# A change to a kernel

A Trainium2 kernel in raw Bass. Each change is traced through the code before it is run; then its result is given, and at the end why.

## The inputs

From the reference program:

~~~python
kernel_name = 'mk_gnn_ffn_d2_gnn_r16_7f3113'
~~~

The reference program's inputs, by name, type and shape:

~~~text
x: float32 [6250, 256]
src: int32 [106250]
dst: int32 [106250]
edge_attr_64: float32 [106250, 64]
L0_gnn_Wq: float32 [256, 256]
L0_gnn_bq: float32 [256]
L0_gnn_Wk: float32 [256, 256]
L0_gnn_bk: float32 [256]
L0_gnn_Wv: float32 [256, 256]
L0_gnn_bv: float32 [256]
L0_gnn_Wskip: float32 [256, 256]
L0_gnn_bskip: float32 [256]
L0_gnn_Wgate: float32 [1, 768]
L0_gnn_bgate: float32 [1]
L0_gnn_ln_w: float32 [256]
L0_gnn_ln_b: float32 [256]
L0_gnn_prelu_a: float32 []
L0_ffn_W_gat: float32 [256, 16]
L0_ffn_att_src: float32 [4, 4]
L0_ffn_att_dst: float32 [4, 4]
L0_ffn_b_gat: float32 [16]
L0_ffn_ln_gamma: float32 [16]
L0_ffn_ln_beta: float32 [16]
L0_ffn_W1: float32 [4, 256, 512]
L0_ffn_b1: float32 [4, 512]
L0_ffn_W2: float32 [4, 512, 256]
L0_ffn_b2: float32 [4, 256]
L0_ffn_edge_index: int32 [2, 65536]
L1_gnn_W: float32 [256, 256]
L1_gnn_W_e: float32 [64, 256]
L1_gnn_att_src: float32 [8, 32]
L1_gnn_att_dst: float32 [8, 32]
L1_gnn_att_edge: float32 [8, 32]
L1_gnn_bias: float32 [256]
L1_gnn_gamma: float32 [256]
L1_gnn_beta: float32 [256]
L1_ffn_Wr: float32 [256, 8]
L1_ffn_br: float32 [8]
L1_ffn_W1: float32 [8, 256, 256]
L1_ffn_b1: float32 [8, 256]
L1_ffn_g1: float32 [8, 256]
L1_ffn_be1: float32 [8, 256]
L1_ffn_m1: float32 [8, 256]
L1_ffn_v1: float32 [8, 256]
L1_ffn_W2: float32 [8, 256, 256]
L1_ffn_b2: float32 [8, 256]
L1_ffn_g2: float32 [8, 256]
L1_ffn_be2: float32 [8, 256]
L1_ffn_m2: float32 [8, 256]
L1_ffn_v2: float32 [8, 256]
L1_ffn_Wo: float32 [8, 256, 256]
L1_ffn_bo: float32 [8, 256]
~~~

## The kernel

This version passes the check below. Parts that the changes do not touch are left out, as marked.

~~~python
from contextlib import ExitStack
import numpy as np
import concourse.bass as bass
from concourse import mybir
F32 = mybir.dt.float32
BF16 = mybir.dt.bfloat16
I32 = mybir.dt.int32
ALU = mybir.AluOpType
ACT = mybir.ActivationFunctionType
AX = mybir.AxisListType.X
P = 128
N = 6250
D = 256
NODE_TILES = -(-N // P)
# ... lines 15 to 24 left out
U = 4
# ... lines 26 to 44 left out
R = 16
# ... lines 46 to 52 left out
        self.eng, self.sem = eng, sem
        self.before, self.per, self.turn, self.here = 0, 0, 0, 0
# ... lines 55 to 61 left out
    def done(self, ins):
        self.here += 1
        ins.then_inc(self.sem, 1)
        self.eng.wait_ge(self.sem, self.before + self.per * self.turn + self.here)
# ... lines 66 to 70 left out
        for sem in self.sems:
            self.nc.gpsimd.sem_clear(sem)
            self.nc.release_semaphore(sem)
    def sb(self, name, shape, dt=F32):
        return self.ctx.enter_context(self.nc.sbuf_tensor(f"{self.name}_{name}", shape, dt))
# ... lines 76 to 79 left out
    def sem(self, name):
        self.sems.append(self.nc.alloc_semaphore(f"{self.name}_{name}"))
        return self.sems[-1]
def bcast_rows(ap, n):
    return ap.partition_broadcast(n)
def stage_constants(nc, T, K, x0_in):
    with ExitStack() as ctx:
# ... lines 87 to 97 left out
        def _(pool):
            pool.iota(frow_i[:, :], pattern=[[1, P]], base=0, channel_multiplier=0).then_inc(made, 1)
            pool.iota(pcol_i[:, :], pattern=[[1, 1]], base=0, channel_multiplier=1).then_inc(made, 1)
# ... lines 101 to 128 left out
class GraphPlan:
# ... lines 130 to 156 left out
        self.loaded = s.sem("loaded")
# ... lines 158 to 164 left out
    def number(self, pool):
        pool.iota(self.num_i[:, :], pattern=[[P, self.num_i.shape[1]]], base=0, channel_multiplier=1).then_inc(self.iotas, 1)
        pool.iota(self.srow_i[:, :].rearrange("p (r k) -> p r k", k=2), pattern=[[1, self.L.blocks * P // 2], [0, 2]], base=0,
# ... lines 168 to 241 left out
class GraphTables:
# ... lines 243 to 256 left out
        self.link = s.sb("link", [ROUNDS, 2 * R])
# ... lines 258 to 343 left out
    def stops(self, dve, link, K):
# ... lines 345 to 350 left out
        link.done(dve.tensor_reduce(self.count[:, :], self.later[:, :], AX, ALU.add))
# ... lines 352 to 361 left out
def stage_sort(nc, T, K, places, plan):
    B = 8
    RING = 4
    TURNS = HOP_TILES // B
    NT = NODE_TILES
    with ExitStack() as ctx:
# ... lines 368 to 396 left out
        loaded = s.sem("loaded")
# ... lines 398 to 427 left out
        def _(dve):
# ... lines 429 to 483 left out
            with dve.Fori(0, TURNS // RING) as i:
                link.loop(i, RING * 4)
                for r in range(RING):
# ... lines 487 to 493 left out
                    link.done(dve.tensor_reduce(pos[:, :], picked[:, :, :], AX, ALU.add))
# ... lines 495 to 568 left out
        def _(pool):
            plan.number(pool)
            pool.iota(loop_i[:, :], pattern=[[P, NT]], base=0, channel_multiplier=1).then_inc(iota_done, 1)
# ... lines 572 to 629 left out
        loaded = s.sem("loaded")
# ... lines 631 to 645 left out
def stage_schedule(nc, T, K, L):
    B, W = L.blocks, L.blocks * P
    with ExitStack() as ctx:
# ... lines 649 to 678 left out
        loaded = s.sem("loaded")
# ... lines 680 to 698 left out
        def _(pool):
            pool.iota(num_i[:, :], pattern=[[P, num_i.shape[1]]], base=0, channel_multiplier=1).then_inc(iotas, 1)
            pool.iota(srow_i[:, :].rearrange("p (r k) -> p r k", k=2), pattern=[[1, W // 2], [0, 2]], base=0, channel_multiplier=0).then_inc(iotas, 1)
# ... lines 702 to 814 left out
    def vector(self, dve, link, c, x=None, out=None):
# ... lines 816 to 878 left out
    H, C = 4, 64
# ... lines 880 to 890 left out
        loaded = s.sem("loaded")
# ... lines 892 to 1013 left out
def stage_l0_edges(nc, T, K):
    L, H, C = GRAPH, 4, 64
# ... lines 1016 to 1019 left out
    NT = NODE_TILES
    B4 = R // U
    NB = 12
    HB = 3
# ... lines 1024 to 1026 left out
    BATCHES = ROUNDS * B4
    AS = 4
    FIRST = 2 * RS + 3
    assert LOOP * B4 % NB == 0 and LOOP * B4 % HB == 0 and ROUNDS == 2 + LOOP * TIMES + 2
    with ExitStack() as ctx:
# ... lines 1032 to 1038 left out
        spread = s.sb("spread", [P, 2, B4 // 2, U * P], BF16)
        hot_t = s.sb("hot_t", [P, HB, U * P])
        apart = s.sb("apart", [P, 2, U, P], BF16)
        hot = s.sb("hot", [P, B4, U, P])
# ... lines 1043 to 1080 left out
        loaded = s.sem("loaded")
# ... lines 1082 to 1118 left out
        def slot(p, b):
            return (B4 * p + b) % NB
# ... lines 1121 to 1128 left out
        def _(sp):
# ... lines 1130 to 1134 left out
            def spread_rows(p, h):
# ... lines 1136 to 1138 left out
                sp.dma_start(spread[:, h, :, :], rel_flat[bass.ds(half * (R // 2 * P), R // 2 * P)].rearrange("(b e) -> b e", b=B4 // 2)
# ... lines 1140 to 1174 left out
        def _(pool):
            pool.iota(lane_i[:, :], pattern=[[0, 2]], base=0, channel_multiplier=1).then_inc(iotas, 1)
            pool.iota(cols_i[:, :], pattern=[[1, P]], base=0, channel_multiplier=0).then_inc(iotas, 1)
# ... lines 1178 to 1186 left out
        def _(act):
            def make_hot_t(p, at, b):
                m = p * B4 + b
                k = (at * B4 + b) % HB
# ... lines 1191 to 1193 left out
                act.activation(hot_t[:, k, :], spread[:, b // 2, b % 2, :], ACT.Abs, bias=K["minus_col"][:, 0:1]).then_inc(rows_apart, 1)
                act.wait_ge(rows_apart, m + 1)
                act.activation(hot_t[:, k, :], hot_t[:, k, :], ACT.Relu, scale=-1.0, bias=K["ones"][:, 0:1]).then_inc(hot_t_ready, 1)
# ... lines 1197 to 1200 left out
            def make_hot(p, b):
                m = p * B4 + b
                act.wait_ge(apart_ready, m + 1)
                if not isinstance(p, int) or p:
                    act.wait_ge(summed, 2 * (m - B4) + 2)
# ... lines 1206 to 1237 left out
            for b in range(B4 + 3):
                make_hot_t(b // B4, b // B4, b % B4)
# ... lines 1240 to 1249 left out
        def _(dve):
# ... lines 1251 to 1270 left out
            def score(p, at, b, k, turn):
                m = p * B4 + b
# ... lines 1273 to 1277 left out
                dve.tensor_reduce(one[:, at % LOOP, b * U * H:(b + 1) * U * H].rearrange("p (u h) -> p u h", h=H),
                                  q.rearrange("p u (h c) -> p u h c", h=H), AX, ALU.add).then_inc(one_ready, 1)
# ... lines 1280 to 1300 left out
            def differences(p):
# ... lines 1302 to 1304 left out
                dve.tensor_reduce(mine[:, :], picked[:, :, :].rearrange("p r k -> p k r"), AX, ALU.add).then_inc(mine_ready, 1)
# ... lines 1306 to 1336 left out
            def round_(p, at, turn, ahead, now_, behind, two_behind):
# ... lines 1338 to 1340 left out
                def score_of(b):
                    if ahead:
                        score(p + 1, at + 1, b, slot(at + 1, b), turn + (B4 * (at + 1) + b) // NB)
# ... lines 1344 to 1371 left out
            for b in range(B4):
# ... lines 1373 to 1387 left out
        def _(pe):
# ... lines 1389 to 1391 left out
            def expand(p, at, b, tile):
                m = p * B4 + b
# ... lines 1394 to 1396 left out
                for u in range(U):
                    mm = pe.matmul(pk[:, b % 2, u * D:(u + 1) * D], hot_t[:, (at * B4 + b) % HB, u * P:(u + 1) * P],
                                   keys[:, bass.ds(tile[u // 2], 1), :], start=True, stop=True)
                mm.then_inc(expanded, 1)
            def sums(p, at, b, k, *stops):
                m = p * B4 + b
# ... lines 1403 to 1412 left out
            def turn_scores(p, at):
                pe.wait_ge(one_ready, B4 * (p + 1))
# ... lines 1415 to 1421 left out
            def turn_weights(p):
                pe.wait_ge(fade_mat_ready, p + 1)
                if not isinstance(p, int) or p:
                    pe.wait_ge(rhs_ready, B4 * p)
# ... lines 1426 to 1428 left out
            def round_(p, at, two_ahead, ahead, now_, behind):
# ... lines 1430 to 1432 left out
                def expand_of(n):
                    if ahead if n < B4 else two_ahead:
                        expand(p + 1 + n // B4, at + 1 + n // B4, n % B4, tile[2 * n - 2:2 * n])
# ... lines 1436 to 1456 left out
            for m in range(B4 + 1):
                expand(m // B4, m // B4, m % B4, tile[2 * m:2 * m + 2])
# ... lines 1459 to 1468 left out
    B, S = L.blocks, L.steps
# ... lines 1470 to 1493 left out
        loaded = s.sem("loaded")
# ... lines 1495 to 1654 left out
def split_in_three(dve, link, whole, parts):
    for k in range(2):
        link.done(dve.tensor_copy(parts[k], whole))
        link.done(dve.tensor_tensor(whole, whole, parts[k], ALU.subtract))
    return dve.tensor_copy(parts[2], whole)
class EdgeScores:
    L, H, A = GRAPH, 8, 64
    TILES = 8
    RING = 8
# ... lines 1664 to 1669 left out
        A, H = self.A, self.H
# ... lines 1671 to 1695 left out
    def vector(self, dve, link, T):
        A, H = self.A, self.H
# ... lines 1698 to 1700 left out
        for k in range(2):
            dve.tensor_reduce(self.ve[k * A:(k + 1) * A, k * H:(k + 1) * H],
                              self.we[k * A:(k + 1) * A, :].rearrange("p (h c) -> p h c", h=H), AX, ALU.add).then_inc(self.ve_ready, 1)
# ... lines 1704 to 1739 left out
def stage_l0_finish_and_hop_project(nc, T, K):
    H, W = 4, D
    V = W // H + 1
    E = EdgeScores
    with ExitStack() as ctx:
# ... lines 1745 to 1766 left out
        loaded = [s.sem("loaded0"), s.sem("loaded1")]
# ... lines 1768 to 1783 left out
        h_to_dst = hs.sb("to_dst", [P, NODE_TILES, H])
        h_loaded = hs.sem("loaded")
# ... lines 1786 to 1863 left out
        def _(dve):
# ... lines 1865 to 1869 left out
            def finish(c, h, turn):
# ... lines 1871 to 1881 left out
                dve.tensor_reduce(z[:, :], t1[:, :, :], AX, ALU.add).then_inc(z_ready, 1)
# ... lines 1883 to 1908 left out
            def hop_rows(c):
# ... lines 1910 to 1917 left out
                dve.tensor_reduce(h_row[:, :, HW:HW + H], h_t1[:, 0, :, :].rearrange("p (t h) e -> p t h e", t=TPC), AX, ALU.add
                                  ).then_inc(row_ready, 1)
                dve.tensor_reduce(h_to_dst[:, c * TPC:(c + 1) * TPC, :].rearrange("p t h -> p (t h)"), h_t1[:, 1, :, :],
                                  AX, ALU.add).then_inc(dst_ready, 1)
# ... lines 1922 to 1943 left out
                        n.scalar(act, K, c)
            for m in range(E.RING):
                edges.load(act, T, m, m)
            act.wait_ge(params, 80)
            chunk(0, E.PER, E.RING)
            with act.Fori(1, CHUNKS - 2) as c:
                chunk(c, E.PER, E.RING)
            chunk(CHUNKS - 2, E.PER, E.RING)
            chunk(CHUNKS - 1, E.HALVES - (CHUNKS - 1) * E.PER, 0)
            for at in range(E.HALVES - 3, E.HALVES):
                edges.keep(act, at, at)
            for c in range(2):
                hn.scalar(act, K, c)
            for c in range(CHUNKS):
                act.wait_ge(h_turned, c + 1)
                if c >= 2:
                    act.wait_ge(projected, c - 1)
                for a in range(0, 2 * ROWS, 512):
                    b = min(a + 512, 2 * ROWS)
                    ins = act.activation(h_xt[:, c % 2, a:b], h_pt[c % 2][:, a:b], ACT.Copy)
                ins.then_inc(h_xt_ready, 1)
                if 2 <= c + 1 < CHUNKS:
                    hn.scalar(act, K, c + 1)
        @block.tensor
        def _(pe):
            pe.wait_ge(edges.ve_ready, 2)
            pe.sem_inc(edges.attr_t_ready, E.BANKS)
            pe.sem_inc(edges.edge_ready, E.BANKS)
            for at in range(3):
                edges.turn(pe, K, at, at, 0)
            with pe.Fori(0, CHUNKS - 1) as c:
                for m in range(E.PER):
                    edges.turn(pe, K, c * E.PER + m + 3, m + 3, c * (E.PER // E.RING) + (m + 3) // E.RING)
                    edges.score(pe, c * E.PER + m, m)
            for at in range((CHUNKS - 1) * E.PER, E.HALVES):
                if at + 3 < E.HALVES:
                    edges.turn(pe, K, at + 3, at + 3, (at + 3) // E.RING)
                edges.score(pe, at, at)
            def hop_turn(c, tiles):
                for k in tiles:
                    mm = pe.transpose(h_pt[c % 2][:, k * P:(k + 1) * P], xns(c)[:, k % TPC, k // TPC * P:(k // TPC + 1) * P], K["ident"][:, :])
                if tiles[-1] == 2 * TPC - 1:
                    mm.then_inc(h_turned, 1)
            def hop_project(c):
                pe.wait_ge(h_xt_ready, c + 1)
                for t in range(TPC):
                    for f in range(2):
                        mm = pe.matmul(h_out(c)[:, t * HW:(t + 1) * HW], h_xt[:, c % 2, f * ROWS + t * P:f * ROWS + (t + 1) * P],
                                       h_w[:, f, :], start=(f == 0), stop=(f == 1))
                mm.then_inc(projected, 1)
            pe.wait_ge(edges.attr_t_ready, E.BANKS + E.HALVES)
            pe.wait_ge(edges.edge_ready, E.BANKS + E.HALVES)
            pe.wait_ge(h_loaded, 48)
            for c in range(2):
                pe.wait_ge(hn.xn_ready, c + 1)
                hop_turn(c, range(2 * TPC))
            hop_project(0)
            for c in range(2, CHUNKS):
                hop_project(c - 1)
                pe.wait_ge(hn.xn_ready, c + 1)
                hop_turn(c, range(FIRST))
                pe.wait_ge(row_ready, c - 1)
                hop_turn(c, range(FIRST, 2 * TPC))
            hop_project(CHUNKS - 1)
def stage_l1_edges(nc, T, K, acc):
    L, H, C = GRAPH, 8, 32
    V = C + 1
    WV = H * V
    ROW = WV + H
    NT = NODE_TILES
    B4 = R // U
    SUMS = 4
    assert 3 * RS % SUMS == 0
    with ExitStack() as ctx:
        s = Scope(nc, ctx, "w")
        src = s.sb("src", [P, L.steps], I32)
        rel = s.sb("rel", [P, L.steps])
        i_row = s.sb("i_row", [1, L.stops], I32)
        ij_row = s.sb("ij_row", [1, ROUNDS + 2, 2 * RS], I32)
        got = s.sb("got", [P, 3, R, ROW])
# ... lines 2024 to 2033 stand in the diff
        rel0 = s.sb("rel0", [H, ROUNDS])
        lane_i = s.sb("lane_i", [P, 2], I32)
        lane = s.sb("lane", [P, 2])
        cols_i = s.sb("cols_i", [H, P], I32)
        cols = s.sb("cols", [H, P])
        diag = s.sb("diag", [P, R])
# ... lines 2040 to 2046 stand in the diff
        bwd = s.sb("bwd", [P, P])
        tops = s.sb("tops", [P, P])
        exps = s.sb("exps", [P, P])
        ends = s.sb("ends", [P, R, 2])
        picked = s.sb("picked", [P, R, 2])
        mine = s.sb("mine", [P, 2])
        chain = s.sb("chain", [H, 2 * R + 1])
        of = s.sb("of", [H, 2 * R + 2])
        c_left = s.sb("c_left", [H, 2 * R + 1])
        c_top = s.sb("c_top", [H, 2 * R + 1])
        c_right = s.sb("c_right", [H, 2 * R + 1])
        drop = s.sb("drop", [H, 1])
        fade = s.sb("fade", [H, 1])
        fade_mat = s.sb("fade_mat", [H, H])
        first_hot = s.sb("first_hot", [H, P])
        pd = s.ps("pd", [P, 512])
        px = s.ps("px", [P, 512])
        pwf = s.ps("pwf", [P, 512])
        pa = s.ps("pa", [P, SUMS, 512])
        p_one, p_chain, p_tops = px[:, 0:P], px[0:H, P:P + 2 * R], px[:, 2 * P:2 * P + 2 * R]
        p_weight, p_fade = pwf[:, 0:P], pwf[:, P:P + H]
# ... lines 2068 to 2074 stand in the diff
        edge_in = s.sem("edge_in")
        got_in = [s.gather_sem(f"got_in{k}") for k in range(3)]
        src_in = s.sem("src_in")
        apart_ready = s.sem("apart_ready")
        spread_apart = s.sem("spread_apart")
# ... lines 2080 to 2086 stand in the diff
        early_free = s.sem("early_free")
        chained = s.sem("chained")
        tops_ready = s.sem("tops_ready")
        drop_ready = s.sem("drop_ready")
        fade_ready = s.sem("fade_ready")
        fade_mat_ready = s.sem("fade_mat_ready")
        fade_out = s.sem("fade_out")
        tops_out = s.sem("tops_out")
        diff_ready = s.sem("diff_ready")
        exp_ready = s.sem("exp_ready")
        weights_out = s.sem("weights_out")
        rhs_ready = s.sem("rhs_ready")
        hot_ready = s.sem("hot_ready")
        summed = s.sem("summed")
        added = s.sem("added")
        block = ctx.enter_context(nc.Block())
        rel_flat = T[L.name + "_rel_rows16"].rearrange("s e -> (s e)")
        WHY = "the numbers of tiles are clamped where they are made"
        DVE, PE = mybir.EngineType.DVE, mybir.EngineType.PE
        def values(of, engine):
            return nc.values_load_multi_w_load_instructions(of, engines=[engine], min_val=0, max_val=L.pairs - 1,
                                                            skip_runtime_bounds_check_because=WHY)[1]
        def tiles(found):
            return [nc.s_assert_within(x, 0, NT - 1, skip_runtime_bounds_check_because=WHY) for x in found]
        def mask_rows(p, a, b):
            return T[L.name + "_masks"][bass.ds(p * R, R), a:b].unsqueeze(1).broadcast_to((R, H, b - a))
        def load_masks(dma, p):
            dma.dma_start(early[:, :], mask_rows(p, 0, EARLY)).then_inc(early_in, 16)
            dma.dma_start(late[:, :], mask_rows(p, EARLY, MASK)).then_inc(late_in, 16)
        @block.sync
        def _(sp):
            def spread_rel(p):
                for h in range(2):
                    if not isinstance(p, int):
                        sp.wait_ge(hot_t_ready, (p - 1) * B4 + 2 * h + 2)
                    sp.dma_start(spread[:, 2 * h:2 * h + 2, :], rel_flat[bass.ds((2 * p + h) * (R // 2 * P), R // 2 * P)]
                                 .rearrange("(b e) -> b e", b=2).partition_broadcast(P)).then_inc(spread_in[h], 16)
            sp.dma_start(src[:, :], T[L.name + "_src_t"]).then_inc(src_in, 16)
            sp.dma_start(rel[:, :], T[L.name + "_rel_t"]).then_inc(loaded, 16)
            sp.dma_start(i_row[:, :], T[L.name + "_i_row"][0:L.stops].rearrange("(a s) -> a s", a=1)).then_inc(loaded, 16)
            first = RS - 2
            sp.dma_start(ij_row[:, 1, 2:RS], T[L.name + "_i_row"][0:first].rearrange("(a s) -> a s", a=1)).then_inc(loaded, 16)
            sp.dma_start(ij_row[:, 2:ROUNDS + 2, 0:RS],
                         T[L.name + "_i_row"][first:first + ROUNDS * RS].rearrange("(a p s) -> a p s", a=1, s=RS)).then_inc(loaded, 16)
            sp.dma_start(ij_row[:, 0:ROUNDS, RS:2 * RS],
                         T[L.name + "_j_row"][0:L.stops].rearrange("(a p s) -> a p s", a=1, s=RS)).then_inc(loaded, 16)
            sp.dma_start(to_dst[:, :, :], T["l1_adst"]).then_inc(loaded, 16)
            sp.dma_start(edge[:, :, :], T[L.name + "_edge"]).then_inc(edge_in, 16)
            with nc.allow_non_contiguous_dma(reason="one value of each round"):
                sp.dma_start(rel0[:, :], T[L.name + "_rel_rows"][0:L.steps, 0:1].rearrange("(p r) a -> p (r a)", r=R)[:, 0]
                             .partition_broadcast(H)).then_inc(loaded, 16)
            sp.wait_ge(set_up, 1)
            sp.dma_start(links[:, :, 1:1 + 2 * R], T[L.name + "_links"].partition_broadcast(H)).then_inc(loaded, 16)
            spread_rel(0)
            with sp.Fori(1, ROUNDS) as p:
                spread_rel(p)
        @block.gpsimd
        def _(pool):
            pool.iota(lane_i[:, :], pattern=[[0, 2]], base=0, channel_multiplier=1).then_inc(iotas, 1)
            pool.iota(cols_i[:, :], pattern=[[1, P]], base=0, channel_multiplier=0).then_inc(iotas, 1)
            pool.wait_ge(src_in, 16)
            for p in range(ROUNDS):
                for b in range(B4):
                    if p >= 3:
                        pool.wait_ge(summed, RS * (p - 3) + 2 * b + 2)
                    for u in range(b * U, (b + 1) * U):
                        pool.indirect_dma_start(out=got[:, p % 3, u, :], out_offset=None, in_=T["l1_table"],
                                                in_offset=bass.IndirectOffsetOnAxis(ap=src[:, p * R + u:p * R + u + 1], axis=0)
                                                ).then_inc(got_in[p % 3], 16)
        @block.scalar
        def _(act):
            def make_hot(p, k, b):
                n = p * B4 + b
                if not isinstance(p, int) or n >= 3:
                    act.wait_ge(summed, 2 * n - 4)
                act.activation(hot[:, (k * B4 + b) % 3, :, :], apart[:, k, b * U:(b + 1) * U, :], ACT.Relu, scale=-1.0,
                               bias=K["ones"][:, 0:1]).then_inc(hot_ready, 1)
            def make_apart(p, k, b):
                for u in range(b * U, (b + 1) * U):
                    ins = act.activation(apart[:, k, u, :], K["frow"][:, :], ACT.Abs, bias=rel[:, bass.ds(p * R + u, 1)])
                ins.then_inc(apart_ready, 1)
            def make_hot_t(p, b):
                m = p * B4 + b
                if b % 2 == 0:
                    act.wait_ge(spread_in[b // 2], 16 * (p + 1))
                act.activation(spread[:, b, :], spread[:, b, :], ACT.Abs, bias=K["minus_col"][:, 0:1]).then_inc(spread_apart, 1)
                act.wait_ge(spread_apart, m + 1)
                if not isinstance(p, int) or p:
                    act.wait_ge(expanded, m - B4 + 1)
                act.activation(hot_t[:, b, :], spread[:, b, :], ACT.Relu, scale=-1.0,
                               bias=K["ones"][:, 0:1]).then_inc(hot_t_ready, 1)
            def round_(p, k, ahead, now_, behind):
                def hot_of(q, b):
                    if (behind if q == -1 else now_):
                        make_hot(p + q, (k + q) % 3, b)
                def hot_t_of(b):
                    if ahead:
                        make_hot_t(p + 1, b)
                def apart_of(b):
                    if ahead:
                        make_apart(p + 1, (k + 1) % 3, b)
                hot_t_of(0)
                hot_of(-1, 1)
                hot_t_of(1)
                apart_of(0)
                hot_of(-1, 2)
                hot_t_of(2)
                if now_:
                    act.wait_ge(drop_ready, p + 1)
                    act.activation(fade[:, :], drop[:, :], ACT.Exp).then_inc(fade_ready, 1)
                apart_of(1)
                hot_t_of(3)
                hot_of(-1, 3)
                apart_of(2)
                if now_:
                    act.wait_ge(diff_ready, p + 1)
                    act.activation(exps[:, :], now[:, :], ACT.Exp).then_inc(exp_ready, 1)
                    if ahead:
                        load_masks(act, p + 1)
                hot_of(0, 0)
                apart_of(3)
            load_masks(act, 0)
            act.wait_ge(set_up, 2)
            round_(-1, 2, True, False, False)
            round_(0, 0, True, True, False)
            round_(1, 1, True, True, True)
            with act.Fori(0, 18) as i:
                for k in range(3):
                    round_(3 * i + 2 + k, (2 + k) % 3, True, True, True)
            round_(56, 2, True, True, True)
            round_(57, 0, False, True, True)
            round_(58, 1, False, False, True)
        @block.vector
        def _(dve):
            link = Tally(dve, s.sem("dve"))
            link.done(dve.memset(links[:, :, :], -BIG))
            dve.sem_inc(set_up, 1)
            dve.memset(acc[:, :, :], 0.0)
            link.done(dve.memset(chain[:, 0:1], -BIG))
# ... lines 2226 to 2233 stand in the diff
            link.done(dve.tensor_scalar(cols_i[:, :], cols_i[:, :], H - 1, None, ALU.bitwise_and))
            dve.tensor_copy(cols[:, :], cols_i[:, :])
            link.done(dve.tensor_copy(lane[:, :], lane_i[:, :]))
            dve.tensor_scalar(diag[:, :], K["frow"][:, 0:R], lane[:, 0:1], None, ALU.is_equal)
            dve.tensor_scalar(of_head[:, :], K["frow"][:, 0:H], lane[:, 1:2], None, ALU.is_equal)
            link.done(dve.tensor_scalar(to_head[:, :], cols[:, :], K["pcol"][0:H, 0:1], None, ALU.is_equal))
            def score(p, k, turn, pair):
                dve.wait_ge(got_in[k], 16 * R * (turn + 1))
                if isinstance(p, int) and p == 0:
                    dve.wait_ge(edge_in, 16)
                for n in range(RS):
# ... lines 2245 to 2255 stand in the diff
                dve.wait_ge(early_in, 16 * (p + 1))
                dve.wait_ge(one_turned, p + 1)
                link.done(dve.tensor_tensor(now[:, :], p_one, early[:, 0:P], ALU.add))
                dve.tensor_tensor_scan(seg[:, :], early[:, P:2 * P], now[:, :], -BIG, ALU.add, ALU.max)
                link.done(dve.tensor_tensor_scan(bwd[:, ::-1], early[:, P + 1:2 * P + 1][:, ::-1], now[:, ::-1], -BIG, ALU.add, ALU.max))
                dve.tensor_scalar(ends[:, :, 0], diag[:, :], bwd[:, 0:1], None, ALU.mult)
                dve.tensor_scalar(ends[:, :, 1], diag[:, :], seg[:, P - 1:P], None, ALU.mult).then_inc(ends_ready, 1)
                dve.tensor_tensor(tops[:, :], seg[:, :], bwd[:, :], ALU.max).then_inc(early_free, 1)
            def chains(p):
                dve.tensor_copy(of[:, :], links[:, bass.ds(p, 1), :].rearrange("h a n -> h (a n)"))
                dve.wait_ge(chained, p + 1)
                link.done(dve.tensor_copy(chain[:, 1:2 * R + 1], p_chain))
                dve.tensor_tensor_scan(c_left[:, :], of[:, 0:2 * R + 1], chain[:, :], -BIG, ALU.add, ALU.max)
                link.done(dve.tensor_tensor_scan(c_right[:, ::-1], of[:, 1:2 * R + 2][:, ::-1], chain[:, ::-1], -BIG, ALU.add, ALU.max))
                dve.tensor_tensor(c_top[:, :], c_left[:, :], c_right[:, :], ALU.max).then_inc(tops_ready, 1)
                dve.tensor_scalar(first_hot[:, :], K["frow"][0:H, :], rel0[:, bass.ds(p, 1)], None, ALU.is_equal)
                dve.wait_ge(tops_ready, p + 1)
                dve.tensor_tensor(drop[:, :], chain[:, 0:1], c_top[:, 0:1], ALU.subtract).then_inc(drop_ready, 1)
                dve.wait_ge(drop_ready, p + 1)
                link.done(dve.tensor_copy(chain[:, 0:1], c_left[:, 2 * R:2 * R + 1]))
            def differences(p):
                dve.wait_ge(fade_ready, p + 1)
                dve.scalar_tensor_tensor(fade_mat[:, :], K["ident"][0:H, 0:H], fade[:, 0:1], K["ident"][0:H, 0:H], ALU.mult, ALU.subtract
                                         ).then_inc(fade_mat_ready, 1)
                dve.wait_ge(tops_out, p + 1)
                link.done(dve.tensor_tensor(picked[:, :, :], p_tops.rearrange("p (r k) -> p r k", k=2),
                                            diag[:, :].unsqueeze(2).broadcast_to((P, R, 2)), ALU.mult))
                link.done(dve.tensor_reduce(mine[:, :], picked[:, :, :].rearrange("p r k -> p k r"), AX, ALU.add))
                dve.wait_ge(late_in, 16 * (p + 1))
                dve.wait_ge(early_free, p + 1)
                for k in range(2):
                    link.done(dve.scalar_tensor_tensor(tops[:, :], late[:, k * P:(k + 1) * P], mine[:, k:k + 1], tops[:, :], ALU.add, ALU.max))
                dve.tensor_tensor(now[:, :], now[:, :], tops[:, :], ALU.subtract).then_inc(diff_ready, 1)
            def weigh(p, k, b):
                rows = got[:, k, b * U:(b + 1) * U, 0:WV].rearrange("p u (h v) -> p u h v", h=H)
                w = p_weight[:, b * U * H:(b + 1) * U * H].rearrange("p (u h) -> p u h", h=H)
                dve.tensor_tensor(rows, rows, w.unsqueeze(3).broadcast_to((P, U, H, V)), ALU.mult).then_inc(rhs_ready, 1)
            def add(p, k, n, tile):
                g = p * RS + n
                dve.wait_ge(summed, g + 1)
                dve.wait_ge(added, p * (RS + 1) + n + 1)
                to = acc[:, bass.ds(tile, 1), :].rearrange("p a w -> p (a w)")
                dve.tensor_tensor(to, to, pa[:, (k * RS + n) % SUMS, 0:WV], ALU.add).then_inc(added, 1)
            def fade_first(p, tile):
                dve.wait_ge(fade_out, p + 1)
                if not isinstance(p, int) or p:
                    dve.wait_ge(added, p * (RS + 1))
                to = acc[:, bass.ds(tile, 1), :].rearrange("p a (h v) -> p (a h) v", h=H)
                dve.scalar_tensor_tensor(to, p_fade.unsqueeze(2).broadcast_to((P, H, V)), 1.0, to, ALU.add, ALU.mult).then_inc(added, 1)
            def round_(p, k, turn, now_, behind, late_adds):
                one_back, two_back = (k - 1) % 3, (k - 2) % 3
                n = 2 * RS if now_ else RS if behind else 2
                skip = 0 if late_adds else 2
                found = [None] * skip + list(values(ij_row[0:1, bass.ds(p, 1), skip:n].rearrange("a p s -> a (p s)"), DVE))
                tile = [None] * skip + tiles(found[skip:min(n, RS)])
                if now_:
                    score(p, k, turn, found[RS:n])
                if behind:
                    dve.wait_ge(weights_out, p)
                    weigh(p - 1, one_back, 0)
                if late_adds:
                    add(p - 2, two_back, RS - 2, tile[0])
                    add(p - 2, two_back, RS - 1, tile[1])
                if behind:
                    fade_first(p - 1, tile[2])
                if now_:
                    spans(p)
                if behind:
                    weigh(p - 1, one_back, 1)
                    add(p - 1, one_back, 0, tile[2])
                    add(p - 1, one_back, 1, tile[3])
                if now_:
                    chains(p)
                if behind:
                    weigh(p - 1, one_back, 2)
                    add(p - 1, one_back, 2, tile[4])
                    add(p - 1, one_back, 3, tile[5])
                    weigh(p - 1, one_back, 3)
                if now_:
                    differences(p)
                if behind:
                    add(p - 1, one_back, 4, tile[6])
                    add(p - 1, one_back, 5, tile[7])
            score(0, 0, 0, values(ij_row[0:1, 0, RS:2 * RS], DVE))
            spans(0)
            chains(0)
            differences(0)
            round_(1, 1, 0, True, True, False)
            done = link.here
            round_(2, 2, 0, True, True, True)
            done = link.here - done
            with dve.Fori(0, 17) as i:
                link.loop(i, 3 * done)
                for k in range(3):
                    round_(3 * i + 3 + k, k, i + 1, True, True, True)
            link.leave(17)
            for p in range(54, ROUNDS):
                round_(p, p % 3, p // 3, True, True, True)
            round_(ROUNDS, ROUNDS % 3, 0, False, True, True)
# ... lines 2355 to 2369 stand in the diff
                pe.wait_ge(hot_ready, p * B4 + b + 1)
                for n in range(2 * b, 2 * b + 2):
                    if not isinstance(p, int) or p * RS + n >= SUMS:
                        pe.wait_ge(added, p * (RS + 1) + n - SUMS + 2 + (n - SUMS) // RS)
                    for u in range(2 * n, 2 * n + 2):
                        mm = pe.matmul(pa[:, (k * RS + n) % SUMS, 0:WV], hot[:, (k * B4 + b) % 3, u - b * U, :], got[:, k, u, 0:WV],
                                       start=(u == 2 * n), stop=(u == 2 * n + 1))
                    mm.then_inc(summed, 1)
            def hop(p, b):
                if b == 0:
                    pe.wait_ge(one_ready, p + 1)
                    pe.transpose(p_one, one[:, :], K["ident"][:, :]).then_inc(one_turned, 1)
                elif b == 1:
                    pe.wait_ge(ends_ready, p + 1)
                    pe.matmul(p_chain, of_head[:, :], ends[:, :, :].rearrange("p r k -> p (r k)"), start=True, stop=True).then_inc(chained, 1)
                elif b == 2:
                    pe.wait_ge(tops_ready, p + 1)
                    pe.matmul(p_tops, to_head[:, :], c_top[:, 1:1 + 2 * R], start=True, stop=True).then_inc(tops_out, 1)
                else:
                    pe.wait_ge(fade_mat_ready, p + 1)
                    if not isinstance(p, int) or p:
                        pe.wait_ge(rhs_ready, B4 * p)
                    pe.matmul(p_fade, first_hot[:, :], fade_mat[:, :], start=True, stop=True).then_inc(fade_out, 1)
                    pe.wait_ge(exp_ready, p + 1)
                    pe.transpose(p_weight, exps[:, :], K["ident"][:, :]).then_inc(weights_out, 1)
            def round_(p, k, ahead, now_, behind):
                if ahead:
                    tile = tiles(values(i_row[0:1, bass.ds((p + 1) * RS, RS)], PE))
                def sums_of(b):
                    if behind:
                        sums(p - 1, (k - 1) % 3, b)
                def hop_of(n):
                    if now_:
                        hop(p, n)
                def expand_of(b):
                    if ahead:
                        expand(p + 1, b, tile)
                hop_of(0)
                sums_of(0)
                expand_of(0)
                hop_of(1)
                sums_of(1)
                expand_of(1)
                hop_of(2)
                sums_of(2)
                expand_of(2)
                expand_of(3)
                sums_of(3)
                hop_of(3)
            round_(-1, 2, True, False, False)
            round_(0, 0, True, True, False)
            round_(1, 1, True, True, True)
            with pe.Fori(0, 18) as i:
                for k in range(3):
                    round_(3 * i + 2 + k, (2 + k) % 3, True, True, True)
            round_(56, 2, True, True, True)
            round_(57, 0, False, True, True)
            round_(58, 1, False, False, True)
def stage_hop_sum(nc, T, K, weight, rows, acc, loads):
    L, H, W = HOP, 4, 16
    C = W // H
    Q = W + H
    S = U // 2 * DEPTH
    TURN = DEPTH * U
    PIECE = 6
    PIECES = L.turns // PIECE
    BANKS = 4
    assert PIECES * PIECE == L.turns and S * 3 * Q <= 512
    with ExitStack() as ctx:
        s = Scope(nc, ctx, "af")
        rel = s.sb("rel", [P, L.steps])
        rel16 = s.sb("rel16", [P, L.steps], BF16)
        number = s.sb("number", [P, P, TURN], BF16)
        stop_i = s.sb("stop_i", [P, L.stops], I32)
        stop = s.sb("stop", [P, L.stops])
        keep = s.sb("keep", [P, L.stops])
        later = s.sb("later", [P, L.stops])
        count = s.sb("count", [P, 1])
        last_i = s.sb("last_i", [P, 1], I32)
        last = s.sb("last", [1, NODE_TILES], I32)
        parts = s.sb("parts", [P, 2, PIECE * TURN, 3, Q], BF16)
# ... lines 2451 to 2453 left out
        loaded = s.sem("loaded")
# ... lines 2455 to 2493 left out
        def _(act):
            for p in range(PIECES):
                if p >= 2:
                    act.wait_ge(summed, 2 + (p - 1) * PIECE)
                for k in range(3):
                    act.wait_ge(left_ready, 3 * p + k + 1)
                    part = parts[:, p % 2, :, k, :]
# ... lines 2501 to 2504 left out
        def _(dve):
            link = Tally(dve, s.sem("dve"))
            def prepare(p, at, k):
# ... lines 2508 to 2512 left out
                else:
                    part = parts[:, at % 2, :, k - 1, :]
# ... lines 2515 to 2522 left out
            def take(t, bank):
                dve.wait_ge(summed, 2 + t + 1)
                dve.tensor_reduce(each[:, bass.ds(t * S, S), :], pa[:, bank, 0:S * 3 * Q].rearrange("p (s k q) -> p s q k", k=3, q=Q),
                                  AX, ALU.add).then_inc(taken, 1)
# ... lines 2527 to 2546 left out
            link.done(dve.tensor_reduce(count[:, :], later[:, :], AX, ALU.add))
# ... lines 2548 to 2557 left out
        def _(pe):
            def turn(t, at, k, bank):
                pe.wait_ge(hot_ready, t + 1)
                pe.wait_ge(taken, t + 1)
                for h in range(DEPTH):
                    for u in range(U):
                        to = h * (U // 2) + u // 2
                        mm = pe.matmul(pa[:, bank, to * 3 * Q:(to + 1) * 3 * Q], hot[:, k, :, h * U + u],
                                       parts[:, at // PIECE % 2, at % PIECE * TURN + h * U + u, :, :].rearrange("p k q -> p (k q)"),
# ... lines 2567 to 2586 left out
        self.loaded = s.sem("loaded")
# ... lines 2588 to 2605 left out
def stage_hop_gate(nc, T, K, acc, loads):
    H, E, NT = 4, 4, NODE_TILES
    W = H * E
    with ExitStack() as ctx:
# ... lines 2610 to 2626 left out
        loaded = s.sem("loaded")
# ... lines 2628 to 2640 left out
        def _(dve):
# ... lines 2642 to 2649 left out
            link.done(dve.tensor_reduce(m[:, :], a[:, :, :], AX, ALU.add))
# ... lines 2651 to 2653 left out
            link.done(dve.tensor_reduce(v[:, :], b[:, :, :], AX, ALU.add))
# ... lines 2655 to 2661 left out
            link.done(dve.tensor_reduce(sc[:, :, :], a[:, :, :].rearrange("p t (h e) -> p t e h", h=H), AX, ALU.add))
            link.done(dve.tensor_scalar(sc[:, :, :], sc[:, :, :], 1.0 / H, None, ALU.mult))
            dve.tensor_copy(order[:, :], K["frow"][:, 0:E])
            for k in range(2):
                link.done(dve.tensor_reduce(best[:, k, :], sc[:, :, :], AX, ALU.max))
# ... lines 2667 to 2669 left out
                link.done(dve.tensor_reduce(first[:, :], at[:, :, :], AX, ALU.min))
# ... lines 2671 to 2690 left out
def stage_hop_scores_and_experts(nc, T, K, score, kept):
    L, H, W, KEEP = HOP, 4, 20, 16
# ... lines 2693 to 2698 left out
    RING = 8
# ... lines 2700 to 2710 left out
    with ExitStack() as ctx:
# ... lines 2712 to 2716 left out
        to_dst = s.sb("to_dst", [P, NODE_TILES, H])
        dst_parts = s.sb("dst_parts", [P, NODE_TILES, 3 * H], BF16)
        from_dst = s.sb("from_dst", [P, RING, U * H])
# ... lines 2720 to 2732 left out
        pd = s.ps("pd", [P, 2, 512])
        loaded = s.sem("loaded")
# ... lines 2735 to 2739 left out
        parts_ready = s.sem("parts_ready")
# ... lines 2741 to 2756 left out
        def _(sp):
# ... lines 2758 to 2761 left out
            sp.dma_start(to_dst[:, :, :], T["f_adst"]).then_inc(loaded, 16)
# ... lines 2763 to 2837 left out
        def _(dve):
# ... lines 2839 to 2844 left out
            link.done(split_in_three(dve, link, to_dst[:, :, :], [dst_parts[:, :, k * H:(k + 1) * H] for k in range(3)]))
            dve.sem_inc(parts_ready, 1)
            dve.sem_inc(dst_taken, 2)
            with dve.Fori(0, CHUNKS) as c:
                link.loop(c, 2)
                for k in range(SLOTS):
# ... lines 2851 to 2866 left out
                    dve.tensor_reduce(from_dst[:, h, :], pd[:, h % 2, 0:U * 3 * H].rearrange("p (u k h) -> p u h k", k=3, h=H), AX,
                                      ALU.add).then_inc(dst_taken, 1)
                    dve.wait_ge(dst_taken, 2 + g + 1)
                    dve.tensor_tensor(sums[:, h, :].rearrange("p (u h) -> p u h", h=H), got[:, h, :, KEEP:W],
                                      from_dst[:, h, :].rearrange("p (u h) -> p u h", h=H), ALU.add).then_inc(summed, 1)
# ... lines 2872 to 2876 left out
        def _(pe):
# ... lines 2878 to 2888 left out
            pe.wait_ge(parts_ready, 1)
            with pe.Fori(0, CHUNKS) as c:
                pe.wait_ge(xt_ready, c + 1)
                for k in range(SLOTS):
# ... lines 2893 to 2918 left out
                    for u in range(U):
                        mm = pe.matmul(pd[:, h % 2, u * 3 * H:(u + 1) * 3 * H], hot[:, h, u * P:(u + 1) * P],
                                       dst_parts[:, bass.ds(tile[(k % LOAD * U + u) // 2], 1), :], start=True, stop=True)
                    mm.then_inc(dst_out, 1)
def stage_l1_project(nc, T, K, loads):
    H, E = 8, 4
    V = D // H + 1
    WV = H * V
    with ExitStack() as ctx:
# ... lines 2928 to 2930 left out
        loaded, chunk_in = loads.loaded, loads.chunk_in
# ... lines 2932 to 2935 left out
        to_dst = s.sb("to_dst", [P, NODE_TILES, H])
# ... lines 2937 to 2950 left out
        def _(sp):
# ... lines 2952 to 2964 left out
            sp.dma_start(T["l1_adst"], to_dst[:, :, :]).then_inc(stored, 16)
# ... lines 2966 to 2969 left out
        def _(dve):
# ... lines 2971 to 2977 left out
            for k in range(2):
                ins = dve.tensor_reduce(w_att[:, :, k * H:(k + 1) * H],
                                        by_att[:, k, :, :].rearrange("p f (h c) -> p f h c", h=H), AX, ALU.add)
# ... lines 2981 to 2998 left out
        def _(act):
            act.wait_ge(ones_set, 1)
            def rows(c):
# ... lines 3002 to 3007 left out
                act.activation(to_dst[:, bass.ds(c * TPC, TPC), :], p_att[:, :, 1, :], ACT.Copy)
# ... lines 3009 to 3032 left out
def stage_l1_finish_and_experts3(nc, T, K, sums):
# ... lines 3034 to 3036 left out
    with ExitStack() as ctx:
# ... lines 3038 to 3042 left out
        before = Statistics(z)
# ... lines 3044 to 3072 left out
        loaded = s.sem("loaded")
# ... lines 3074 to 3131 left out
        def _(dve):
# ... lines 3133 to 3171 left out
            def route(c):
# ... lines 3173 to 3176 left out
                link.done(dve.tensor_reduce(mx[:, :], logit[:, :, :], AX, ALU.max))
# ... lines 3178 to 3180 left out
                link.done(dve.tensor_reduce(den[:, :], prob_next[:, :, :], AX, ALU.add))
# ... lines 3182 to 3400 left out
~~~

## The check

Each version is built for the chip and then run in the instruction-level simulator with its race detector on. The run must end, and the outputs must be finite and agree with the reference within bounds. A version can fail by a data race, a semaphore race, a deadlock, NaN or inf, wrong values, a read of memory that it has not written, or a refusal by the build. The simulator fills memory that was never written with NaN and refuses most reads of bytes that still belong to an earlier tile.

## Change 1, to the kernel above

~~~diff
--- before.py
+++ after.py
@@ -2024,10 +2024,9 @@
         edge = s.sb("edge", [P, L.tiles, H])
         spread = s.sb("spread", [P, B4, U * P], BF16)
         to_dst = s.sb("to_dst", [P, NT, H])
-        parts = s.sb("parts", [P, NT, 3, H], BF16)
         apart = s.sb("apart", [P, 3, R, P], BF16)
         hot = s.sb("hot", [P, 3, U, P])
-        hot_t = s.sb("hot_t", [P, B4, U * P], BF16)
+        hot_t = s.sb("hot_t", [P, B4, U * P])
         early = s.sb("early", [P, EARLY])
         late = s.sb("late", [P, 2 * P])
         links = s.sb("links", [H, ROUNDS, 2 * R + 2])
@@ -2040,7 +2039,6 @@
         of_head = s.sb("of_head", [P, H])
         to_head = s.sb("to_head", [H, P])
         base = s.sb("base", [P, R, H])
-        from_dst = s.sb("from_dst", [P, R, H])
         one = s.sb("one", [P, R * H])
         now = s.sb("now", [P, P])
         seg = s.sb("seg", [P, P])
@@ -2068,7 +2066,6 @@
         loaded = s.sem("loaded")
         iotas = s.sem("iotas")
         set_up = s.sem("set_up")
-        parts_ready = s.sem("parts_ready")
         spread_in = [s.sem(f"spread_in{h}") for h in range(2)]
         early_in = s.sem("early_in")
         late_in = s.sem("late_in")
@@ -2080,7 +2077,6 @@
         hot_t_ready = s.sem("hot_t_ready")
         expanded = s.sem("expanded")
         dst_taken = s.sem("dst_taken")
-        based = s.sem("based")
         one_ready = s.sem("one_ready")
         one_turned = s.sem("one_turned")
         ends_ready = s.sem("ends_ready")
@@ -2226,8 +2222,6 @@
             dve.wait_ge(loaded, 8 * 16)
             link.done(dve.tensor_scalar(rel[:, :], rel[:, :], -1.0, None, ALU.mult))
             dve.sem_inc(set_up, 1)
-            link.done(split_in_three(dve, link, to_dst[:, :, :], [parts[:, :, k, :] for k in range(3)]))
-            dve.sem_inc(parts_ready, 1)
             dve.wait_ge(iotas, 2)
             dve.tensor_scalar(lane_i[:, 0:1], lane_i[:, 0:1], H.bit_length() - 1, None, ALU.arith_shift_right)
             dve.tensor_scalar(lane_i[:, 1:2], lane_i[:, 1:2], H - 1, None, ALU.bitwise_and)
@@ -2245,11 +2239,9 @@
                     ins = dve.tensor_tensor(base[:, 2 * n:2 * n + 2, :], got[:, k, 2 * n:2 * n + 2, WV:ROW],
                                             edge[:, bass.ds(pair[n] * 2, 2), :], ALU.add)
                 dve.wait_ge(expanded, B4 * (p + 1))
-                dve.tensor_reduce(from_dst[:, :, :], pd[:, 0:R * 3 * H].rearrange("p (r k h) -> p r h k", k=3, h=H), AX, ALU.add
+                dve.tensor_tensor(base[:, :, :], base[:, :, :], pd[:, 0:R * H].rearrange("p (r h) -> p r h", h=H), ALU.add
                                   ).then_inc(dst_taken, 1)
                 dve.wait_ge(dst_taken, p + 1)
-                dve.tensor_tensor(base[:, :, :], base[:, :, :], from_dst[:, :, :], ALU.add).then_inc(based, 1)
-                dve.wait_ge(based, p + 1)
                 flat = base[:, :, :].rearrange("p r h -> p (r h)")
                 dve.scalar_tensor_tensor(one[:, :], flat, 0.2, flat, ALU.mult, ALU.max).then_inc(one_ready, 1)
             def spans(p):
@@ -2355,15 +2347,15 @@
             round_(ROUNDS + 1, (ROUNDS + 1) % 3, 0, False, False, True)
         @block.tensor
         def _(pe):
-            pe.wait_ge(parts_ready, 1)
+            pe.wait_ge(loaded, 8 * 16)
             def expand(p, b, tile):
                 pe.wait_ge(hot_t_ready, p * B4 + b + 1)
                 if b == 0 and not (isinstance(p, int) and p == 0):
                     pe.wait_ge(dst_taken, p)
                 for u in range(U):
                     r = b * U + u
-                    mm = pe.matmul(pd[:, r * 3 * H:(r + 1) * 3 * H], hot_t[:, b, u * P:(u + 1) * P],
-                                   parts[:, bass.ds(tile[r // 2], 1), :, :].rearrange("p a k h -> p (a k h)"), start=True, stop=True)
+                    mm = pe.matmul(pd[:, r * H:(r + 1) * H], hot_t[:, b, u * P:(u + 1) * P],
+                                   to_dst[:, bass.ds(tile[r // 2], 1), :].rearrange("p a h -> p (a h)"), start=True, stop=True)
                 mm.then_inc(expanded, 1)
             def sums(p, k, b):
                 pe.wait_ge(rhs_ready, p * B4 + b + 1)
~~~

### Trace

1. The diff, hunk by hunk.
 - SBUF: `parts` (BF16 [P, NT, 3, H]) goes; `hot_t` turns from BF16 to F32.
 - `from_dst` (F32 [P, R, H]) goes.
 - Semaphores `parts_ready` and `based` go.
 - Vector set-up: the three-way split of `to_dst` and its `sem_inc` go.
 - `score`: the reduce of `pd` into `from_dst` and the later add become one `tensor_tensor` on `base` and `pd[:, 0:R * H]`, which increments `dst_taken`; the `based` pair goes.
 - Tensor queue: the start waits on `loaded` at 128; `expand` multiplies F32 `hot_t` by F32 `to_dst` into `pd[:, r * H:(r + 1) * H]`.

2. Space. `hot_t` is 4 x 512 elements per partition, so 4096 bytes become 8192. `parts` gives back 49 x 3 x 8 x 2 = 2352 bytes and `from_dst` 16 x 8 x 4 = 512. The net growth is 4096 - 2864 = 1232 bytes per partition. `L.tiles`, `EARLY` and the outer allocations are defined in left-out lines, so the total cannot be formed. The growth is small and nothing printed points to an overflow.

3. The start wait on the tensor queue. The increments of `loaded` on the sync queue are `rel`, `i_row`, three into `ij_row`, `to_dst`, `rel0` and `links`: eight transfers of 16, total 128. `8 * 16` is therefore the full count and is met only when all have landed. Can it hang? The `links` transfer follows `sp.wait_ge(set_up, 1)`, and the vector queue increments `set_up` after the first memset of `links`, before its own wait on `loaded`. No step needs the tensor queue, so it is reached. It covers both `to_dst` and `i_row`, which the tensor queue reads.

4. Does the loss of `parts_ready` leave a writer of `to_dst` behind? The old split subtracted from `to_dst` in place, and it is removed with its semaphore. After that the DMA is the only printed writer, so the tensor queue reads whole F32 values. The removed split was also the only user of `parts`.

5. The new matmul operands. `hot_t[:, b, u * P:(u + 1) * P]` is [128, 128] F32 and `to_dst[:, tile, :]` flattened is [128, 8] F32. Both lie in SBUF and both are F32, as with `hot` and `got` in `sums`. The output is 8 F32 columns. For r = 0 they are 0:8, for r = 7 they are 56:64, for r = 15 they are 120:128, inside the 512 columns of `pd`. Each has `start=True, stop=True`, so clearing written bits over the bank harms no later accumulation; the Trainium skill's PSUM page says bits, not data, are cleared.

6. The writer of `hot_t`. The activation writes `hot_t[:, b, :]` from BF16 `spread`, with `act.wait_ge(expanded, m - B4 + 1)` ahead of reuse. For p = 1, b = 0, m = 4 the wait is 1, the first expansion of that slot. The matmul waits `hot_t_ready` at p * 4 + b + 1. The dtype change alters neither count.

7. Reuse of `pd`. `expand(p, 0, ...)` waits `dst_taken` at p; the vector queue increments it once per score when the new add completes. For p = 1 it needs 1, for p = 57 it needs 57, and 58 increments are made in all. The add reads `pd` after `expanded` reaches 4 * (p + 1). The layout (r, h) matches the matmul columns. The add has one PSUM input and one SBUF input, which the vector engine allows.

8. The neighbours of that add on the vector queue. The code before it is
 `for n in range(RS):` ... `ins = dve.tensor_tensor(base[:, 2 * n:2 * n + 2, :], got[...], edge[...], ALU.add)`,
 then `dve.wait_ge(expanded, B4 * (p + 1))`, then the new `dve.tensor_tensor(base[:, :, :], base[:, :, :], pd[...], ALU.add)`. By the line numbers of the hunk these are contiguous. `ins` receives no `then_inc`. Is the add, which reads all 128 values of `base` and overwrites them, ordered behind the eight adds that have just written them?

9. Before the change the instruction after the loop was the reduce of `pd` into `from_dst`, which did not touch `base`. It incremented `dst_taken`, and `dve.wait_ge(dst_taken, p + 1)` stood before the first read of `base`. The vector queue being strict FIFO, that completion stood behind the eight adds. That wait now follows the instruction that reads `base`, so it orders only the final `scalar_tensor_tensor`.

10. Does `expanded` order it instead? It is incremented by matmuls of `expand(p, ...)`. Those wait on `hot_t_ready` from the scalar queue and, for b = 0, on `dst_taken` at p, an event of score p - 1. For p = 0 the set is `loaded` and `hot_t_ready` only. Nothing in that chain follows the `base` adds of score p. With p = 1, `expanded` can stand at 8 as soon as `dst_taken` is 1 and `hot_t` is ready, independent of when the n = 7 add on `base[:, 14:16, :]` finishes. With p = 57 it is the same, at 232.

11. Is queue order enough? The Trainium skill's vector-engine page states that the flush between two vector instructions does not make a same-engine read after write safe, and that a tail of the previous output was measured stale without a semaphore. A wait on another engine's semaphore does not prove that the n = 7 add has landed. Elsewhere this queue closes such dependences on its own completions: `link.done(...)` before `seg` and `bwd` are read, `tops_ready` before `drop`, `dst_taken` before `flat`. Here none stands between write and read, so the pair is unordered, first in `score(0, ...)` and then in every round.

12. The remaining place: `flat` is read after `dst_taken` at p + 1, which the new add increments, so dropping `based` is closed there.

13. Weighing. Counts, shapes, the PSUM reuse and the start wait all hold. The in-place add on `base` lacks any completion behind the loop that fills it, in every round and already in the first. The forecast is a data race on `base`, reported by the detector ahead of any comparison of values.

Verdict before the run: it fails with a data race (chance of passing: 6 in 100).

### Result

The version failed with a data race.

~~~text
RaceCondition: Single-core race (core 0)
READ(w_base) without proper synchronization with prior op WRITE(w_base) which is DVE instruction #5611, but this READ is only synchronized with DVE instructions through #5610.
Prior Instruction I-22197 : DVE TensorTensor out=[dt.float32@w_base_set:[[128, 128], [1, 16]]] in=[dt.float32@w_got_set+264:[[13056, 128], [272, 2], [1, 8]], dt.float32@w_edge_set:R[DVE_tmp_22204][[6656, 128], [1, 16]]] op=AluOpType.add 
Current Instruction I-22270 : DVE TensorTensor wait:S[w_expanded]>=4 out=[dt.float32@w_base_set:[[128, 128], [1, 128]]] in=[dt.float32@w_base_set:[[128, 128], [1, 128]], dt.float32@w_pd_set:[[512, 128], [1, 128]]] op=AluOpType.add  update:S[w_dst_taken]++1
~~~

## Trying a fix

Step 8 names this fault. DVE #5611, writing 16 columns at offset 0 of `w_base_set`, is the n = 0 add; I-22270, waiting on `w_expanded` >= 4, is the new 128-column add of `score(0, ...)`, synchronized with its own queue only through #5610.

~~~diff
--- before.py
+++ after.py
@@ -2239,4 +2239,5 @@
                     ins = dve.tensor_tensor(base[:, 2 * n:2 * n + 2, :], got[:, k, 2 * n:2 * n + 2, WV:ROW],
                                             edge[:, bass.ds(pair[n] * 2, 2), :], ALU.add)
+                link.done(ins)
                 dve.wait_ge(expanded, B4 * (p + 1))
                 dve.tensor_tensor(base[:, :, :], base[:, :, :], pd[:, 0:R * H].rearrange("p (r h) -> p r h", h=H), ALU.add
~~~

`ins` is the n = 7 add; its completion on the in-order queue covers all eight adds before the new add reads `base`. The tally gains one per score; `done` is measured over `round_(2, ...)`, which scores once like each looped round, so `link.loop` stays right. The wait needs no other engine. What remains is a second hidden fault in the F32 matmul or in left-out lines, which looks unlikely. Chance of passing: 92 in 100.

The patched version passed the check.

The run confirms that waiting for the n = 7 add orders all eight adds before the new add reads `base`, and that the tally still counts right; the patched version was not run on a chip. It cures the fault. The fused add and the removal of `based` both stay, and no part of the change is given up. The run tested the change's hunks together, so none is proven alone.

## Why change 1 failed

The rule that decides is in the Trainium skill's vector-engine page: queue order does not make a same-engine read after write safe. In the passing kernel the reduce of `pd` stood there. It did not touch `base`, and `dve.wait_ge(dst_taken, p + 1)` preceded the first read.

Whether a chip is harmed is unclear (not run): the page reports stale tails between adjacent operations and none after one intervening operation. Only the last add is adjacent to the read.

The trace in hindsight. The forecast was right, and steps 8 to 11 decided it. Step 4 is false in "The removed split was also the only user of `parts`": the old matmul in `expand` read `parts` too, and the diff changes that operand as well. Step 10 is false in saying that for p = 1 `expanded` can stand at 8 as soon as `dst_taken` is 1 and `hot_t` is ready. In the tensor queue `expand(1, 3)` also stands behind the hops of round 0, which wait for `one_ready`, `ends_ready` and `tops_ready` at 1. Those are events of round 0, ahead of the adds of score 1, so its conclusion holds. Steps 10 and 11 illustrate with n = 7, while the write reported is that of n = 0; the finding covers all eight. Recounted and correct: 1232 bytes of growth, 128 for `loaded`, 58 scores, 232 for `expanded` at p = 57. Step 2 leaves the total open because of left-out lines; the run got past the build, so space was no obstacle. The failing run does not settle the values of the F32 expansion; the patched version passes with it.

To carry over. When a fused vector operation newly reads and overwrites a buffer that earlier vector operations filled, check that an explicit drain or a wait stands between them, the wait being for their completion or for an event that is itself ordered after their completion; a wait that used to follow an unrelated operation may now come too late.
